# A change to a kernel

A Trainium2 kernel in raw Bass. Each change is traced through the code before it is run; then its result is given, and at the end why.

## The inputs

From the reference program:

~~~python
kernel_name = 'mk_conv_seq_d4_conv_nchw64_r4_4caf64'
~~~

The reference program's inputs, by name, type and shape:

~~~text
x: float32 [8, 16, 64, 64]
L0_conv_gn_w: float32 [16]
L0_conv_gn_b: float32 [16]
L0_conv_gate_w: float32 [16, 16]
L0_conv_gate_b: float32 [16]
L0_conv_upd_w: float32 [16, 16]
L0_conv_upd_b: float32 [16]
L1_conv_w1: float32 [96, 16]
L1_conv_g1: float32 [96]
L1_conv_b1: float32 [96]
L1_conv_m1: float32 [96]
L1_conv_v1: float32 [96]
L1_conv_wd: float32 [96, 1, 3, 3]
L1_conv_g2: float32 [96]
L1_conv_b2: float32 [96]
L1_conv_m2: float32 [96]
L1_conv_v2: float32 [96]
L1_conv_we: float32 [8, 16, 96]
L1_conv_g3: float32 [16]
L1_conv_b3: float32 [16]
L1_conv_m3: float32 [16]
L1_conv_v3: float32 [16]
L1_conv_wr: float32 [8, 16]
L1_conv_br: float32 [8]
L2_conv_w1: float32 [16, 16, 3, 3]
L2_conv_b1: float32 [16]
L2_conv_ow1: float32 [18, 16, 3, 3]
L2_conv_ob1: float32 [18]
L2_conv_g1: float32 [16]
L2_conv_be1: float32 [16]
L2_conv_w2: float32 [16, 16, 3, 3]
L2_conv_b2: float32 [16]
L2_conv_ow2: float32 [18, 16, 3, 3]
L2_conv_ob2: float32 [18]
L2_conv_g2: float32 [16]
L2_conv_be2: float32 [16]
L3_conv_centers1: float32 [16, 144]
L3_conv_gamma1: float32 [16]
L3_conv_beta1: float32 [16]
L3_conv_centers2: float32 [16, 144]
L3_conv_gamma2: float32 [16]
L3_conv_beta2: float32 [16]
~~~

## The kernel

This version passes the check below. Parts that the changes do not touch are left out, as marked.

~~~python
from contextlib import ExitStack
import numpy as np
import concourse.bass as bass
from concourse import mybir
F32 = mybir.dt.float32
I32 = mybir.dt.int32
BF16 = mybir.dt.bfloat16
ALU = mybir.AluOpType
ACT = mybir.ActivationFunctionType
AX = mybir.AxisListType
P = 128
B, C, H, W = 8, 16, 64, 64
N = H * W
CH = 512
NCH = N // CH
PIECE = N // 4
CR = CH // W
HID, NT = 96, B * 96 // P
Q = 32
NG3 = HID // Q
NGRP = B * NG3
E = 8
K = 9
PW = W + 2
PADN = PW * PW
XW = W + 4
XN = XW * XW
BLK = 16
BR = H // BLK
BPX = BR * W
QW = 16
NBK = 6
X0 = [0, 11, 22, 33, 44, 54]
WB = [11, 11, 10]
NU = len(WB)
HALO = 3
XQ = W + 2 * HALO
SLOTS = 4
NB = H // SLOTS
KR = K * SLOTS
ER = KR + 3
TW = 22
SX = W // 2
NM = NB // 2
GR = 2 * SLOTS
MROWS = GR + 2
KP = 16
ZROWS = 12
CHUNKS = [(0, 17), (17, 33), (33, 49), (49, 64)]
CHUNK_ROWS = 17
XLIM, YLIM, XMID = 1.5, 1.0, 0.5
EPS = 1e-5
D2_EPS = 1e-12
REACH = 67
SPAN = REACH + 1
NG = 5
VEC = {}
# ... lines 58 to 64 left out
NVEC = sum(w for _, w in VEC.values())
WREP = {}
# ... lines 67 to 70 left out
NWREP = sum(w for _, w in WREP.values())
CONST = {}
# ... lines 73 to 76 left out
NCONST = sum(w for _, w in CONST.values())
# ... lines 78 to 80 left out
    def put(name, value):
        o, w = CONST[name]
        c[:, o:o + w] = value
# ... lines 84 to 106 left out
def build(nc, x, const, entries, vectors, weights, offset_weights, out):
    with ExitStack() as ctx:
        SIZE = 53200
        arena = ctx.enter_context(nc.sbuf_tensor("arena", [P, SIZE], F32))
        taken = [0]
        def place(width, at=None):
            if at is None:
                at = taken[0]
                taken[0] += width
            assert at + width <= SIZE, (at, width)
            return at
        def ap(at, dims, p0=0, pn=P):
            return bass.AP(arena, at + p0 * SIZE, [[SIZE, pn]] + [list(d) for d in dims])
        def cols(at, n, p0=0, pn=P):
            return ap(at, [[1, n]], p0, pn)
        CON = place(NCONST)
        VE = place(NVEC)
        WR = place(NWREP)
        def con(name, i=0, n=None):
            o, w = CONST[name]
            return cols(CON + o + i, w if n is None else n)
        def vec(name, i=0, n=1, pn=P):
            o, _ = VEC[name]
            return cols(VE + o + i, n, 0, pn)
        SMALL = place(800)
        small_at = [SMALL]
        def small(n):
            small_at[0] += n
            assert small_at[0] <= SMALL + 800
            return small_at[0] - n
        MATS = place(2 * P + NT * P + NGRP * Q + NT * K * Q)
        W_GATE, W_UPD, W_HID = MATS, MATS + P, MATS + 2 * P
        W_OUT = W_HID + NT * P
        W_DIAG = W_OUT + NGRP * Q
        W_XS, W_WR = W_GATE, W_UPD
        W_CONV = [MATS, W_DIAG]
        W_S64 = [W_OUT, W_DIAG + 2 * K * Q]
        assert 2 * K * Q <= (2 + NT) * P and K * 64 <= NGRP * Q and 2 * K * Q + K * 64 <= NT * K * Q
        BIG = taken[0]
        T_HID = [place(N) for _ in range(NT)]
        T_PAD = [place(PADN) for _ in range(4)]
        XIN = place(N)
        XA = T_PAD[0]
        INS = ER * W
        GS = ER * TW
        RING = 4
        IN = BIG
        G = IN + 4 * INS
        YA = G + RING * 3 * GS
        assert YA + N <= XA
        SAMP = XA + XN
        SPAR = 2 * GR * K * SX
        SR = GR * K * SX
        SE = SAMP + 2 * SPAR
        ZB = SE + 2 * 3 * SX
        ZROW = NBK * 64
        ZC = ZB + ZROWS * ZROW
        ZCB = CHUNK_ROWS * C
        ZCS = NBK * ZCB
        place(0, ZC + 2 * ZCS)
        XT = SAMP
        RAW = YA
        D1 = SAMP + SPAR
        NATS = 4 * CH
        assert 8 * CH <= SPAR and 2 * NATS <= min(N, SPAR)
        PROJ = T_PAD[3] + PADN - 2 * CH
        xt_d = nc.dram_tensor("columns", [2, XQ, 4, H, C], F32, kind="Internal").ap()
        off_d = nc.dram_tensor("offsets", [2, B * KP, H, W], F32, kind="Internal").ap()
        batch_d = nc.dram_tensor("offsets_by_batch", [2, B, NB, INS], F32, kind="Internal").ap()
        flag_d = nc.dram_tensor("reach", [P, 8], F32, kind="Internal").ap()
        psum = ctx.enter_context(nc.psum_tensor("psum", [P, 8, CH], F32))
        def ps(bank, off, n, pn=P):
            return psum[0:pn, bank, off:off + n]
        def ps_q(quadrant, bank):
            return psum[quadrant * Q:(quadrant + 1) * Q, bank, 0:CH]
        def ps_t(half, bank, off, n):
            return psum[half * 64:(half + 1) * 64, bank, off:off + n]
        def ap_ps(bank, dims, off=0):
            return bass.AP(psum, bank * CH + off, [[8 * CH, P]] + [list(d) for d in dims])
        def sem(name):
            return ctx.enter_context(nc.semaphore(name))
# ... lines 188 to 219 left out
        s_zx, s_zv = sem("window_rows_spread"), sem("window_rows_spread_by_vector")
# ... lines 221 to 223 left out
        s_inx = [sem("even_x_offsets_loaded"), sem("odd_x_offsets_loaded")]
        s_iny = [sem("even_y_offsets_loaded"), sem("odd_y_offsets_loaded")]
        s_ar = [sem("even_offsets_arranged"), sem("odd_offsets_arranged")]
        s_u, s_nd, s_g = sem("offset_distances_ready"), sem("y_terms_ready"), sem("tent_products_ready")
        s_un, s_se = sem("samples_ready"), sem("samples_copied")
# ... lines 229 to 241 left out
        def conv_bank(m):
            return 4 if m % 2 == 0 else 0
        HALF = N // 2
        HALF_ROWS = H // 2 + 2
        def dw_bank(t, half):
            return 0 if t >= 4 and half == 1 else 4
        STAT, MV, GV, NC_ = small(6 * NCH), small(4), small(4), small(4)
        ROUT, ROUTL = small(B * E), small(B * E)
        BN = small(3 * NT)
        B2Q = small(2 * NG3)
        NBV = 2 * NT + 1 + NG3
        BV = small(NBV)
        S3, B3 = small(1), small(1)
        WDS = small(NT * K)
        XS = small(1)
        FM = small(4 * 4 * 8)
        FMAX = small(8)
        OB = small(2)
        OBQ = small(4)
        COUNT = small(1)
        ENTRY = small(6)
        LAST = small(1)
        C2 = small(2)
        T0, T1, T2, T3, T4, T5 = T_HID
        FSEL, FW = IN + 2 * INS, IN + 2 * INS + P
        FO = FW + P
        FN = FO + 2 * BPX
        FTY, FTX, FROW, FACC = (FN + (2 + i) * BPX for i in range(4))
        FSUM = G
        FCONV = FSUM + 2 * K
        assert FACC + BPX <= G and FCONV + 2 * K * P <= YA
        FALL = IN
        FKEY = FALL + P * 8
        FHIT = FKEY + K * BLK
        FATTR = FHIT + K * BLK
        FREACH = FATTR + 6 * K * BLK
        FNUMBER = FREACH + 2 * K * BLK
        FTAP = FNUMBER + K * BLK
        assert FNUMBER + 5 * K * BLK <= IN + 2 * INS
        REGION = 2 * CR
        RP = REGION + 2
        PAIRN = RP * PW
        SQ3 = BIG
        HS3 = SQ3 + max(XN, 4 * PAIRN)
        D3 = HS3 + max(PW, 4 * RP) * W
        XP3 = D3 + N
        OUT3 = XP3 + 4 * PAIRN
        assert OUT3 + N <= XA
        W_DT = [place(K * P, SAMP), place(K * P, SAMP + K * P)]
        JUNK = SAMP + 2 * K * P
        def xa_rows(ch):
            return ap(XA + (ch * CR + 2) * XW + 2, [[XW, CR], [1, W]])
        def pad_rows(buf, row, col):
            return ap(buf + row * PW + col, [[PW, CR], [1, W]])
        def loaded(eng, at, low, high):
            return eng.value_load(cols(at, 1, 0, 1).bitcast(I32), min_val=low, max_val=high)
        def in_rows(n):
            return ER if n in (0, NB - 1) else KR
        def in_at(n, axis):
            return IN + (n % 2 * 2 + axis) * INS
        def in_count(L, n):
            return 32 * (NB // 2 * L + n // 2 + 1)
        def arranged(L, n):
            return 16 * (26 * L + 3 * (n // 2 + 1) + (2 if n % 2 == 0 or n == NB - 1 else 0))
        def g_at(unit, d):
            return G + (unit % RING * 3 + d) * GS
        def z_at(row, blk):
            return ZB + (row - 1) % ZROWS * ZROW + blk * 64
        def fresh_rows(n):
            return (0 if n == 0 else SLOTS * n + 1), min(SLOTS * n + SLOTS + 1, H)
        def window_rows(n):
            first, end = fresh_rows(n)
            c = next(c for c, (a, b) in enumerate(CHUNKS) if a <= first < b)
            return c, ((0, 1), (1, end)) if n == 0 else ((first, end),)
        def spread_part(eng, c, a, b, i):
            return eng.tensor_scalar(ap(z_at(a, 0) + i * C, [[64, NBK], [ZROW, b - a], [1, C]]),
                                     ap(ZC + c % 2 * ZCS + (a - CHUNKS[c][0]) * C, [[ZCB, NBK], [C, b - a], [1, C]]),
                                     con("image4", i, 1), None, ALU.mult)
        SHARED = 2
        def row_parts(bank, s, rho, y, rows):
            return ((ap(YA + y * W + WB[0] * s, [[W, rows], [TW, 2], [1, WB[0]]]),
                     ap_ps(bank, [[SX, rows], [WB[0], 2], [1, WB[0]]], rho * SX)),
                    (ap(YA + y * W + 2 * TW + WB[2] * s, [[W, rows], [1, WB[2]]]),
                     ap_ps(bank, [[SX, rows], [1, WB[2]]], rho * SX + 2 * WB[0])))
        UNITS = NB * NU
        @block.sync
        def _(sp):
            for i in range(4):
                sp.dma_start(cols(XIN + i * PIECE, PIECE),
                             x.rearrange("b c h w -> (b c) (h w)")[:, i * PIECE:(i + 1) * PIECE]
                             ).then_inc(s_x[i], 16)
            sp.dma_start(cols(CON, NCONST), const).then_inc(s_const, 16)
            sp.dma_start(cols(VE, NVEC), vectors).then_inc(s_vec, 16)
            sp.dma_start(cols(WR, NWREP), weights).then_inc(s_wrep, 16)
            sp.wait_ge(s_padz, 1)
            for first in (0, W + HALO):
                for r in range(2):
                    sp.dma_start(bass.AP(xt_d.tensor, (r * XQ + first) * 4 * H * C, [[H * C, 4 * HALO], [1, H * C]]),
                                 cols(T_PAD[3], H * C, 0, 4 * HALO)).then_inc(s_zp, 16)
            def store_offsets(L, m):
                sp.wait_ge(s_d1, 4 * L + m + 1)
                for axis in range(2):
                    for h in range(2):
                        sp.dma_start(bass.AP(off_d.tensor, axis * B * KP * N + (2 * m + h) * CH,
                                             [[N, 2 * KP], [2 * KP * N, 4], [1, CH]]),
                                     ap(D1 + m % 2 * NATS, [[CH, 4], [1, CH]], 64 * axis + Q * h, Q)
                                     ).then_inc(s_ds[m], 16)
            def arrange_batch(L, n):
                sp.wait_ge(s_ds[min(SLOTS * n + SLOTS, H - 1) // BLK], 64 * (L + 1))
                def taps(ky, at, step, row, rows):
                    sp.dma_start(bass.AP(batch_d.tensor, n * INS + at, [[NB * INS, 2 * B], [step, 3], [1, rows * W]]),
                                 bass.AP(off_d.tensor, 3 * (ky + 1) * N + row * W,
                                         [[KP * N, 2 * B], [N, 3], [1, rows * W]])).then_inc(s_ar[n % 2], 16)
                for ky in (-1, 0, 1):
                    row = SLOTS * n - ky
                    first, end = max(row, 0), min(row + SLOTS, H)
                    at = 3 * (ky + 1) * SLOTS * W
                    taps(ky, at + (first - row) * W, SLOTS * W, first, end - first)
                    if first > row:
                        taps(ky, at, SLOTS * W, first, 1)
                    if end < row + SLOTS:
                        taps(ky, at + (end - row) * W, SLOTS * W, end - 1, 1)
                if n == 0:
                    taps(-1, KR * W, W, 0, 1)
                if n == NB - 1:
                    taps(1, KR * W, W, H - 1, 1)
            def load_batch(L, n):
                sp.wait_ge(s_ar[n % 2], arranged(L, n))
                if n >= 2:
                    sp.wait_ge(s_g, UNITS * L + NU * (n - 1))
                for axis, done in ((0, s_inx[n % 2]), (1, s_iny[n % 2])):
                    for r in range(2):
                        sp.dma_start(cols(in_at(n, axis), in_rows(n) * W, 64 * r, 64),
                                     bass.AP(batch_d.tensor, (axis * B + 4 * r) * NB * INS + n * INS,
                                             [[0, QW], [NB * INS, 4], [1, in_rows(n) * W]])).then_inc(done, 16)
            sp.wait_ge(s_c1, NCH * NT)
            sp.dma_start(cols(W_CONV[0], 2 * K * Q), offset_weights[0, :, 0:2 * K * Q]).then_inc(s_wc, 16)
            sp.wait_ge(s_proj, NCH)
            sp.dma_start(cols(W_S64[0], K * 64), offset_weights[0, :, 2 * K * Q:]).then_inc(s_ws, 16)
            for L in range(2):
                store_offsets(L, 0)
                arrange_batch(L, 0)
                arrange_batch(L, 1)
                load_batch(L, 0)
                load_batch(L, 1)
                store_offsets(L, 1)
                arrange_batch(L, 2)
                store_offsets(L, 2)
                arrange_batch(L, 3)
                load_batch(L, 2)
                store_offsets(L, 3)
                arrange_batch(L, 4)
                load_batch(L, 3)
                sp.wait_ge(s_am, L + 1)
                sp.dma_start(flag_d, cols(FMAX, 8)).then_inc(s_fd, 16)
                for n in range(4, NB):
                    if n + 1 < NB:
                        arrange_batch(L, n + 1)
                    load_batch(L, n)
                sp.wait_ge(s_fd, 16 * (L + 1))
                sp.wait_ge(s_g, UNITS * L + NU * (NB - 1))
                sp.dma_start(cols(FALL, P * 8, 0, 1),
                             flag_d.rearrange("p k -> (p k)").unsqueeze(0)).then_inc(s_fb, 16)
                sp.dma_start(cols(FNUMBER, 5 * K * BLK, 0, 1),
                             entries.rearrange("k q -> (k q)").unsqueeze(0)).then_inc(s_fb, 16)
                if L == 0:
                    sp.dma_start(cols(W_CONV[1], 2 * K * Q + K * 64), offset_weights[1]).then_inc(s_wc, 16)
            for ch in range(NCH):
                sp.wait_ge(s_res, ch + 1)
                sp.dma_start(out.rearrange("b c h w -> (b c) (h w)")[:, ch * CH:(ch + 1) * CH],
                             cols(OUT3 + ch * CH, CH)).then_inc(s_out, 16)
            sp.wait_ge(s_out, 16 * NCH)
        @block.vector
        def _(dve):
            v = nc.vector
            count = [0]
            def link(ins):
                count[0] += 1
                ins.then_inc(s_v, 1)
                dve.wait_ge(s_v, count[0])
            def channel_stats(src, arrived, count_, shift=None):
                for ch in range(NCH):
                    if ch % 2 == 0:
                        dve.wait_ge(arrived[ch // 2], count_)
                    ins = v.bn_stats(cols(STAT + 6 * ch, 6), cols(src + ch * CH, CH))
                link(ins)
                link(v.bn_aggr(cols(MV, 2), cols(STAT, 6 * NCH)))
                if shift is not None:
                    link(v.tensor_tensor(cols(MV, 1), cols(MV, 1), shift, ALU.add))
                v.scalar_tensor_tensor(cols(MV + 1, 1), cols(MV, 1), cols(MV, 1), cols(MV + 1, 1), ALU.mult,
                                       ALU.add).then_inc(s_stat, 1)
# ... lines 433 to 449 left out
            def by_image(at, name, width):
                o, _ = CONST["same_image"]
                return v.tensor_tensor(ap(at, [[width, B], [1, width]]),
                                       ap(WR + WREP[name][0], [[0, B], [1, width]]),
                                       ap(CON + o, [[C, B], [0, width]]), ALU.mult)
# ... lines 455 to 506 left out
            def clip_hidden(t, half):
                first, end = (0, HALF_ROWS) if half == 0 else (HALF_ROWS, PW)
                dve.wait_ge(s_relu, NCH * t + (5 if half == 0 else NCH))
                part = cols(T_PAD[t % 4] + first * PW, (end - first) * PW)
                v.tensor_scalar(part, part, 6.0, None, ALU.min).then_inc(s_clip, 1)
            def clip_depthwise(t, half):
                dve.wait_ge(s_dwa, 8 * t + 4 * half + 4)
                part = cols(T_HID[t] + half * HALF, HALF)
                v.tensor_scalar(part, part, 6.0, None, ALU.min).then_inc(s_hid, 1)
# ... lines 516 to 556 left out
            def copy_columns(L, g_):
                dve.wait_ge(s_tp, 8 * L + g_ + 1)
                v.tensor_copy(ap(XT + 4 * g_ * C, [[C, 4], [H // 2 * C, B], [1, C]]),
                              ap_ps(g_, [[P, 4], [C, B], [1, C]])).then_inc(s_xtv, 1)
            def bound_offsets(L, m):
                dve.wait_ge(s_cve, 16 * L + 4 * m + 4)
                if m >= 2:
                    dve.wait_ge(s_ds[m - 2], 64 * (L + 1))
                raw, d1 = RAW + m % 2 * NATS, D1 + m % 2 * NATS
                link(v.tensor_scalar(cols(d1, NATS), cols(raw, NATS), con("minus_limit"), con("limit"), ALU.max,
                                     ALU.min))
                v.tensor_tensor(ap(d1, [[W, 4 * 8], [1, W]], 0, 64), ap(d1, [[W, 4 * 8], [1, W]], 0, 64),
                                ap(CON + CONST["ramp"][0], [[0, 4 * 8], [1, W]], 0, 64), ALU.add).then_inc(s_d1, 1)
            def reach(L, m):
                ins = v.tensor_reduce(cols(FM + m * 32, 32), ap(RAW + m % 2 * NATS, [[W, 32], [1, W]]), AX.X, ALU.max,
                                      apply_absolute_value=True)
                ins.then_inc(s_red, 1)
                if m == 3:
                    dve.wait_ge(s_red, 4 * (L + 1))
                    v.tensor_reduce(cols(FMAX, 8), ap(FM, [[1, 8], [8, 16]]), AX.X, ALU.max).then_inc(s_am, 1)
            def batch(L, n):
                rows = in_rows(n)
                tx, ty = in_at(n, 0), in_at(n, 1)
                dve.wait_ge(s_u, NB * L + n + 1)
                link(v.tensor_scalar(cols(tx, rows * W), cols(tx, rows * W), 1.0, 1.0, ALU.min, ALU.subtract))
                for u in range(NU):
                    unit = NU * n + u
                    part = lambda at: ap(at + u * TW, [[W, rows], [1, 2 * WB[u]]])
                    term = lambda d: ap(g_at(unit, d), [[TW, rows], [1, 2 * WB[u]]])
                    dve.wait_ge(s_nd, UNITS * L + unit + 1)
                    v.scalar_tensor_tensor(term(0), term(0), 0.0, part(tx), ALU.min, ALU.mult)
                    v.scalar_tensor_tensor(term(1), term(1), 1.0, part(tx), ALU.subtract, ALU.mult)
                    v.scalar_tensor_tensor(term(2), part(ty), 0.0, part(tx), ALU.min, ALU.mult).then_inc(s_g, 1)
            def spread_windows(L, n):
                c, parts = window_rows(n)
                dve.wait_ge(s_zc[c % 2], 128 * L + 64 * (c // 2 + 1))
                dve.wait_ge(s_un, UNITS * L)
                for a, b in parts:
                    for i in (2, 3):
                        ins = spread_part(v, c, a, b, i)
                ins.then_inc(s_zv, 1)
            def add_shared_rows(L, j):
                dve.wait_ge(s_yc, NM * L + j + 1)
                for s in range(2):
                    for own, new in row_parts(4 + 2 * (j % 2) + s, s, 0, GR * j - 1, 2):
                        ins = v.tensor_tensor(own, own, new, ALU.add)
                ins.then_inc(s_yd, 1)
            def far_link(ins, last=False):
                ins.then_inc(s_fc, 1)
                if last:
                    dve.wait_ge(s_fc, dve.snap(far_chain) + 1)
                dve.reg_add(far_chain, far_chain, 1)
                if not last:
                    dve.wait_ge(s_fc, dve.snap(far_chain))
# ... lines 611 to 614 left out
            def far_block(L):
                every = lambda at, n: ap(at, [[K * BLK, n], [1, K * BLK]], 0, 1)
                far_link(v.tensor_reduce(cols(LAST, 1, 0, 1), every(FKEY, 1), AX.X, ALU.max))
                far_link(v.tensor_scalar(every(FHIT, 1), every(FKEY, 1), cols(LAST, 1, 0, 1), None, ALU.is_equal))
                v.tensor_tensor(every(FATTR, 4), every(FTAP, 4),
# ... lines 620 to 658 left out
                def tent_before_relu(dst, off, i):
                    far_link(v.tensor_scalar(cols(dst, BPX), cols(off, BPX), -1.0, step_at(i + 1), ALU.mult, ALU.add))
                    far_link(v.scalar_tensor_tensor(cols(dst, BPX), cols(off, BPX), step_at(i - 1), cols(dst, BPX),
                                                    ALU.subtract, ALU.min))
# ... lines 663 to 686 left out
            def far_samples(L):
                dve.wait_ge(s_fb, 32 * (L + 1))
                flat = lambda at: cols(at, K * BLK, 0, 1)
                both = cols(FREACH, 2 * K * BLK, 0, 1)
                for i, axis in enumerate((1, 0)):
                    for h in range(2):
                        ins = v.tensor_reduce(ap(FREACH + i * K * BLK + h * 8, [[BLK, K], [1, 8]], 0, 1),
                                              ap(FALL + (axis * 4 + h * 2) * 128, [[8, K], [1, 8], [128, 2]], 0, 1),
                                              AX.X, ALU.max)
                link(ins)
                link(v.tensor_scalar(flat(FREACH + K * BLK), flat(FREACH + K * BLK), XMID, None, ALU.subtract))
                link(v.tensor_scalar(cols(FATTR, 2 * K * BLK, 0, 1), both, REACH - 2.0, None, ALU.min))
                link(v.scalar_tensor_tensor(both, both, 1.0, cols(FATTR, 2 * K * BLK, 0, 1), ALU.is_gt, ALU.mult))
                link(v.tensor_scalar(both, both, 1.0, None, ALU.add))
                link(v.tensor_tensor(flat(FHIT), flat(FREACH), flat(FREACH + K * BLK), ALU.max))
                link(v.tensor_scalar(flat(FHIT), flat(FHIT), 1.0, None, ALU.is_gt))
                link(v.tensor_reduce(cols(LAST, 1, 0, 1), flat(FHIT), AX.X, ALU.add))
# ... lines 704 to 711 left out
            def distance_weights(L):
                o = WR + WREP[f"dt{L}"][0]
                link(v.tensor_scalar(cols(o, K * C), cols(o, K * C), -2.0, None, ALU.mult))
                v.tensor_tensor(ap(W_DT[L], [[P, K], [C, B], [1, C]]), ap(o, [[C, K], [0, B], [1, C]]),
                                ap(CON + CONST["same_image"][0], [[0, K], [C, B], [0, C]]),
                                ALU.mult).then_inc(s_dw3, 1)
                link(v.tensor_tensor_reduce(cols(JUNK, K * C), cols(WR + WREP[f"cn{L}"][0], K * C),
                                            cols(WR + WREP[f"cn{L}"][0], K * C), 1.0, 0.0, ALU.mult, ALU.add,
                                            cols(C2 + L, 1)))
            def layer2(L):
                bound_offsets(L, 0)
                for g_ in (1, 3, 5, 7):
                    copy_columns(L, g_)
                reach(L, 0)
                for m in (1, 2):
                    bound_offsets(L, m)
                    reach(L, m)
                for n in range(NB):
                    if n < SHARED:
                        spread_windows(L, n)
                    batch(L, n)
                    if n == 0:
                        bound_offsets(L, 3)
                        reach(L, 3)
                    j = n // 2 - 2
                    if n % 2 == 0 and j >= 1:
                        add_shared_rows(L, j)
                add_shared_rows(L, NM - 2)
# ... lines 740 to 750 left out
            def distance(L):
                dve.wait_ge(s_sq, L + 1)
                if L == 0:
                    sq = lambda dx: ap(SQ3 + XW + 1 + dx, [[XW, PW], [1, W]])
                    hs = ap(HS3, [[W, PW], [1, W]])
                else:
                    sq = lambda dx: ap(SQ3 + dx, [[PW, 4 * RP], [1, W]])
                    hs = ap(HS3, [[W, 4 * RP], [1, W]])
                link(v.tensor_tensor(hs, sq(0), sq(1), ALU.add))
                v.tensor_tensor(hs, hs, sq(2), ALU.add).then_inc(s_box, 1)
                for c in range(2):
                    for i in range(4):
                        dve.wait_ge(s_dp, NCH * L + 4 * c + i + 1)
                        v.tensor_scalar(cols(D3 + (2 * i + c) * CH, CH), ps(4 * c + i, 0, CH), cols(C2 + L, 1), D2_EPS,
                                        ALU.add, ALU.max).then_inc(s_d2, 1)
                    for i in range(4):
                        dve.wait_ge(s_dist, NCH * L + 4 * c + i + 1)
# ... lines 768 to 773 left out
            def copy_lower_borders():
                dve.wait_ge(s_hp, 2)
                for j in range(3):
                    ins = v.tensor_copy(ap(XP3 + (RP - 1) * PW + 1, [[PAIRN, 4], [1, W]], Q * j, Q),
                                        psum[Q * j:Q * (j + 1), 4 + j + 1, 4 * W:8 * W].rearrange(
                                            "p (i w) -> p i w", w=W))
                ins.then_inc(s_hv, 1)
# ... lines 781 to 791 left out
        def _(act):
            a = nc.scalar
            def deviation(n):
                act.wait_ge(s_var, n + 1)
                a.activation(cols(GV + 3, 1), cols(GV + 2, 1), ACT.Sqrt).then_inc(s_std, 1)
# ... lines 797 to 811 left out
            def hidden(t, chunks):
                if t == 3:
                    act.wait_ge(s_zp, 64)
                for ch in chunks:
                    act.wait_ge(s_c1, NCH * t + ch + 1)
                    a.activation(pad_rows(T_PAD[t % 4], ch * CR + 1, 1), ap_ps(ch % 4, [[W, CR], [1, W]]),
                                 ACT.Relu, bias=cols(BN + NT + t, 1), scale=cols(BN + t, 1)).then_inc(s_relu, 1)
            def depthwise_relu(t, half):
                for i in range(4):
                    act.wait_ge(s_dw, 8 * t + 4 * half + i + 1)
                    if t == NT - 1:
                        act.wait_ge(s_wo, 1)
                    a.activation(cols(T_HID[t] + half * HALF + i * CH, CH), ps(dw_bank(t, half) + i, 0, CH), ACT.Relu,
                                 bias=cols(B2Q + (4 * t + i) % NG3, 1)).then_inc(s_dwa, 1)
# ... lines 826 to 843 left out
            def copy_columns(L, g_):
                act.wait_ge(s_tp, 8 * L + g_ + 1)
                a.activation(ap(XT + 4 * g_ * C, [[C, 4], [H // 2 * C, B], [1, C]]),
                             ap_ps(g_, [[P, 4], [C, B], [1, C]]), ACT.Copy).then_inc(s_xta, 1)
            def copy_offsets(L, m):
                if m >= 2:
                    act.wait_ge(s_red, 4 * L + m - 1)
                    act.wait_ge(s_d1, 4 * L + m - 1)
                for i in range(4):
                    act.wait_ge(s_cv, 16 * L + 4 * m + i + 1)
                    a.activation(cols(RAW + m % 2 * NATS + i * CH, CH), ps(conv_bank(m) + i, 0, CH), ACT.Identity,
                                 bias=cols(OB + L, 1)).then_inc(s_cve, 1)
            def distances(L, n):
                act.wait_ge(s_inx[n % 2], in_count(L, n))
                tx = cols(in_at(n, 0), in_rows(n) * W)
                a.activation(tx, tx, ACT.Abs, bias=con("minus_q")).then_inc(s_u, 1)
            def y_terms(L, unit):
                n, u = divmod(unit, NU)
                if u == 0:
                    distances(L, n)
                    act.wait_ge(s_iny[n % 2], in_count(L, n))
                if unit >= RING:
                    act.wait_ge(s_un, UNITS * L + unit - RING + 1)
                part = ap(in_at(n, 1) + u * TW, [[W, in_rows(n)], [1, 2 * WB[u]]])
                term = lambda d: ap(g_at(unit, d), [[TW, in_rows(n)], [1, 2 * WB[u]]])
                a.activation(term(0), part, ACT.Copy, scale=-1.0)
                a.activation(term(1), part, ACT.Abs).then_inc(s_nd, 1)
            def copy_samples(L, unit):
                n, u = divmod(unit, NU)
                w, bank = WB[u], unit % 2 * 2
                act.wait_ge(s_un, UNITS * L + unit + 1)
                if n // 2 >= 2:
                    act.wait_ge(s_ct, NM * L + n // 2 - 1)
# ... lines 877 to 884 left out
            def copy_rows(L, j):
                rho = 1 if j == 0 else 2
                y = GR * j - 1 + rho
                act.wait_ge(s_ct, NM * L + j + 1)
                for s in range(2):
                    for own, new in row_parts(4 + 2 * (j % 2) + s, s, rho, y, min(GR * j + GR + 1, H) - y):
                        ins = a.activation(own, new, ACT.Copy)
                ins.then_inc(s_yc, 1)
# ... lines 893 to 956 left out
        def _(pe):
            t_ = nc.tensor
            def group_sums(n, mask):
                pe.wait_ge(s_stat, n + 1)
                t_.matmul(ps(0, 0, 2), con(mask), cols(MV, 2), start=True, stop=True).then_inc(s_grp, 1)
# ... lines 962 to 980 left out
            def hidden(t, chunks):
                for ch in chunks:
                    n = NCH * t + ch
                    if n >= 4:
                        pe.wait_ge(s_relu, n - 3)
                    t_.matmul(ps(ch % 4, 0, CH), cols(W_HID + t * P, P), cols(XIN + ch * CH, CH), start=True,
                              stop=True).then_inc(s_c1, 1)
            def route():
                pe.wait_ge(s_pool_w, 1)
                pe.wait_ge(s_relu, NCH * 2 + 5)
                t_.matmul(ps(0, 0, B * E), cols(W_XS, P), cols(W_WR, B * E), start=True, stop=True).then_inc(s_route, 1)
                pe.wait_ge(s_rl, 1)
            def depthwise(t, half):
                if t < 4 or half == 0:
                    if t + half > 0:
                        pe.wait_ge(s_dwa, 4 * (2 * t + half) if t < 5 else 36)
                elif t == 4:
                    pe.wait_ge(s_relu, NCH * NT)
# ... lines 999 to 1010 left out
            def project(half):
                for m in range(2 * NG3):
                    for j in range(4):
                        for pair in range(4):
                            n = 2 * NG3 * pair + m
                            t, i = divmod(n, 4)
                            ins = t_.matmul(ps_q(pair, 4 * (1 - half) + j), cols(W_OUT + n * Q, Q, Q * j, Q),
                                            cols(T_HID[t] + half * HALF + i * CH, CH, Q * j, Q), start=(m == 0),
                                            stop=(m == 2 * NG3 - 1))
                            if m == 2 * NG3 - 1 and pair == 3:
                                ins.then_inc(s_proj, 1)
# ... lines 1022 to 1037 left out
            for L in range(2):
                def convolve(m):
                    pe.wait_ge(s_xa, NCH * L + max(min(2 * m + 3, NCH), 4))
                    for t in range(K):
                        for i in range(4):
                            for axis in range(2):
                                for h in range(2):
                                    ins = t_.matmul(ps_q(2 * axis + h, conv_bank(m) + i),
                                                    cols(W_CONV[L] + (axis * K + t) * Q, Q, Q * i, Q),
                                                    ap(XA + (BLK * m + 8 * h + t // 3 + 1) * XW + t % 3 + 1,
                                                       [[XW, CR], [1, W]], Q * i, Q),
# ... lines 1049 to 1051 left out
                def turn_columns(g_):
                    for r in range(4 * g_, 4 * g_ + 4):
                        for half in range(2):
                            ins = t_.matmul(ps_t(half, g_, r % 4 * P, P), cols(XA + (half * H // 2 + r + 2) * XW + 2, W),
                                            con("ident"), start=True, stop=True)
                    ins.then_inc(s_tp, 1)
                def sample(unit):
                    n, u = divmod(unit, NU)
                    w, bank = WB[u], unit % 2 * 2
                    pe.wait_ge(s_g, UNITS * L + unit + 1)
                    if u == 0:
                        pe.wait_ge(s_zx, NB * L + n + 1)
                    if n < SHARED:
                        pe.wait_ge(s_zv, SHARED * L + n + 1)
                    if unit >= 2:
                        pe.wait_ge(s_se, UNITS * L + unit - 1)
                    rows_ = [p for p in range(SLOTS * n - 1, SLOTS * n + SLOTS + 1) if 0 <= p < H]
                    for p in rows_:
                        first = max(p - 1 - SLOTS * n, 0)
                        d0 = first - (p - 1 - SLOTS * n)
                        many = min(p + 1 - SLOTS * n, SLOTS - 1) - first + 1
                        for s in range(2):
                            for r in range(2):
                                window = cols(z_at(p, 2 * u + s), 64, 64 * r, 64)
                                ins = t_.matmul(ps_t(s, bank + r, first * K * w, many * K * w), window,
                                                ap(g_at(unit, d0) + first * TW + s * w,
                                                   [[GS + TW, many], [SLOTS * TW, K], [1, w]], 64 * r, 64),
                                                start=(p == rows_[0]), stop=(p == rows_[-1]), skip_group_check=True)
                                if (n, p) in ((0, 0), (NB - 1, H - 1)):
                                    ins = t_.matmul(ps_t(s, bank + r, KR * w, 3 * w), window,
                                                    ap(g_at(unit, 0 if n == 0 else 2) + KR * TW + s * w,
                                                       [[TW, 3], [1, w]], 64 * r, 64),
                                                    start=False, stop=(p == rows_[-1]), skip_group_check=True)
                    ins.then_inc(s_un, 1)
                def contract(j):
                    pe.wait_ge(s_se, UNITS * L + 2 * NU * (j + 1))
                    if j >= 2:
                        pe.wait_ge(s_yc, NM * L + j - 1)
                    if j >= 3:
                        pe.wait_ge(s_yd, (NM - 1) * L + j - 2)
                    for k in range(K):
                        for r in range(2):
                            for s in range(2):
# ... lines 1095 to 1100 left out
                                if (j, k // 3) in ((0, 0), (NM - 1, 2)):
                                    ins = t_.matmul(ps_t(r, bank, (1 if j == 0 else GR) * SX, SX), weights_,
                                                    cols(SE + (r * 3 + k % 3) * SX, SX, 64 * s, 64),
                                                    start=False, stop=(k == K - 1), skip_group_check=True)
# ... lines 1105 to 1150 left out
            def move_borders():
                pe.wait_ge(s_x3, 4)
                for row, step, at in ((REGION, 1, 0), (1, -1, 4 * W)):
                    for j in range(4):
                        if 0 <= j + step < 4:
                            ins = t_.matmul(psum[Q * (j + step):Q * (j + step + 1), 4 + j, at:at + 4 * W],
                                            cols(CON + CONST["ident"][0] + Q * j, Q, Q * j, Q),
                                            ap(XP3 + row * PW + 1, [[PAIRN, 4], [1, W]], Q * j, Q),
                                            start=True, stop=True)
                    ins.then_inc(s_hp, 1)
            def distances(L):
                def image(row, i, j):
                    if L == 0:
                        return ap(XA + (REGION * j + row + 1) * XW + 1, [[XW, CR], [1, W]], Q * i, Q)
                    return ap(XP3 + j * PAIRN + row * PW, [[PW, CR], [1, W]], Q * i, Q)
                def sums(row, i, j):
                    return cols(HS3 + ((REGION * j if L == 0 else RP * j) + row) * W, CH, Q * i, Q)
                for c in range(2):
                    for k in range(K):
                        for i in range(4):
                            for j in range(4):
                                at = image(CR * c + k // 3, i, j)
                                at = bass.AP(at.tensor, at.offset + k % 3, at.ap)
                                t_.matmul(ps_q(j, 4 * c + i), cols(W_DT[L] + k * P + Q * i, Q, Q * i, Q), at,
                                          start=(k == 0), stop=False)
# ... lines 1176 to 1185 left out
            for L in range(2):
                pe.wait_ge(s_dw3, L + 1)
                if L == 0:
                    pe.wait_ge(s_xa, 3 * NCH)
                else:
                    move_borders()
                    pe.wait_ge(s_ha, 1)
# ... lines 1193 to 1197 left out
        def _(pool):
# ... lines 1199 to 1202 left out
            g.memset(cols(W_OUT, NGRP * Q), 0.0).then_inc(s_woz, 1)
            def spread_windows(L, n):
                c, parts = window_rows(n)
                pool.wait_ge(s_zc[c % 2], 128 * L + 64 * (c // 2 + 1))
                if n >= 2:
                    pool.wait_ge(s_un, UNITS * L + NU * (n - 1))
                elif n < SHARED and L == 1:
                    pool.wait_ge(s_un, UNITS * L)
                for a, b in parts:
                    for i in range(2 if n < SHARED else 4):
                        ins = spread_part(g, c, a, b, i)
                ins.then_inc(s_zx, 1)
            def store_columns(L, part):
                first, end = ((0, 20), (20, 32))[part]
                groups = (3, 2) if part == 0 else (4, 4)
                pool.wait_ge(s_xta, 4 * L + groups[0])
                pool.wait_ge(s_xtv, 4 * L + groups[1])
                for half in range(2):
                    for r in range(2):
                        g.dma_start(bass.AP(xt_d.tensor, ((r * XQ + HALO) * 4 * H + half * H // 2 + first) * C,
                                             [[4 * H * C, W], [H * C, 4], [1, (end - first) * C]]),
                                     ap(XT + r * 4 * H // 2 * C + first * C, [[H // 2 * C, 4], [1, (end - first) * C]],
                                        64 * half, 64)).then_inc(s_xs[part], 16)
            def load_windows(L, c):
                if c < 2:
                    pool.wait_ge(s_xs[c], 64 * (L + 1))
                else:
                    pool.wait_ge(s_zx, NB * L + 4 * (c - 1))
                first, end = CHUNKS[c]
                for r in range(2):
                    for blk, many in ((0, NBK - 1), (NBK - 1, 1)):
                        g.dma_start(ap(ZC + c % 2 * ZCS + blk * ZCB, [[ZCB, many], [1, (end - first) * C]], 64 * r, 64),
                                     bass.AP(xt_d.tensor, ((r * XQ + X0[blk]) * 4 * H + first) * C,
                                             [[H * C, 4 * QW], [X0[1] * 4 * H * C, many], [1, (end - first) * C]])
                                     ).then_inc(s_zc[c % 2], 16)
            pool.wait_ge(s_zp, 64)
            for L in range(2):
                store_columns(L, 0)
                store_columns(L, 1)
                load_windows(L, 0)
                load_windows(L, 1)
                for n in range(NB):
                    spread_windows(L, n)
                    if n in (3, 7):
                        load_windows(L, (n + 1) // 4 + 1)
            pool.wait_ge(s_xa, 3 * NCH)
            g.memset(ap(XP3, [[PW, 4 * RP], [PW - 1, 2]]), 0.0)
            g.memset(ap(XP3 + 1, [[PAIRN, 4], [(RP - 1) * PW, 2], [1, W]]), 0.0).then_inc(s_cz, 1)
def layout(i):
# ... lines 1252 to 1255 left out
    def vec(name, value):
        o, w = VEC[name]
        vectors[:, o:o + w] = value.reshape(P, w)
    def wrep(name, value):
        o, w = WREP[name]
        weights[:, o:o + w] = value.reshape(P, w)
    per_channel = lambda a: np.tile(f(a), B)
# ... lines 1263 to 1269 left out
    by_tile = lambda a: np.tile(f(a), (B,) + (1,) * (f(a).ndim - 1)).reshape(NT, P, -1).transpose(1, 0, 2)
# ... lines 1271 to 1273 left out
    for name in ("g2", "b2", "m2", "v2"):
        vec(name + "q", np.tile(f(i["L1_conv_" + name]).reshape(NG3, Q).T, (P // Q, 1)))
    vec("br", np.tile(f(i["L1_conv_br"]), (P, 1)))
# ... lines 1277 to 1281 left out
    per_image = lambda a: np.tile(f(a), (B, 1))
# ... lines 1283 to 1286 left out
    wrep("we", np.tile(f(i["L1_conv_we"]).transpose(2, 0, 1).reshape(NG3, Q, E * C).transpose(1, 0, 2).reshape(Q, -1),
# ... lines 1288 to 1293 left out
        for axis in range(2):
# ... lines 1295 to 1303 left out
def kernel(**inputs):
# ... lines 1305 to 1311 left out
    args = [nc.dram_tensor(k, a.shape, F32, kind="ExternalInput").ap() for k, a in arrays.items()]
    args.append(nc.dram_tensor("out_0", (B, C, H, W), F32, kind="ExternalOutput").ap())
# ... lines 1314 to 1317 left out
~~~

## The check

Each version is built for the chip and then run in the instruction-level simulator with its race detector on. The run must end, and the outputs must be finite and agree with the reference within bounds. A version can fail by a data race, a semaphore race, a deadlock, NaN or inf, wrong values, a read of memory that it has not written, or a refusal by the build. The simulator fills memory that was never written with NaN and refuses most reads of bytes that still belong to an earlier tile.

## Change 1, to the kernel above

~~~diff
--- before.py
+++ after.py
@@ -300,7 +300,7 @@
         def in_at(n, axis):
             return IN + (n % 2 * 2 + axis) * INS
         def in_count(L, n):
-            return 32 * (NB // 2 * L + n // 2 + 1)
+            return 64 * (NB // 2 * L + n // 2 + 1)
         def arranged(L, n):
             return 16 * (26 * L + 3 * (n // 2 + 1) + (2 if n % 2 == 0 or n == NB - 1 else 0))
         def g_at(unit, d):
@@ -317,7 +317,6 @@
             return eng.tensor_scalar(ap(z_at(a, 0) + i * C, [[64, NBK], [ZROW, b - a], [1, C]]),
                                      ap(ZC + c % 2 * ZCS + (a - CHUNKS[c][0]) * C, [[ZCB, NBK], [C, b - a], [1, C]]),
                                      con("image4", i, 1), None, ALU.mult)
-        SHARED = 2
         def row_parts(bank, s, rho, y, rows):
             return ((ap(YA + y * W + WB[0] * s, [[W, rows], [TW, 2], [1, WB[0]]]),
                      ap_ps(bank, [[SX, rows], [WB[0], 2], [1, WB[0]]], rho * SX)),
@@ -365,15 +364,6 @@
                     taps(-1, KR * W, W, 0, 1)
                 if n == NB - 1:
                     taps(1, KR * W, W, H - 1, 1)
-            def load_batch(L, n):
-                sp.wait_ge(s_ar[n % 2], arranged(L, n))
-                if n >= 2:
-                    sp.wait_ge(s_g, UNITS * L + NU * (n - 1))
-                for axis, done in ((0, s_inx[n % 2]), (1, s_iny[n % 2])):
-                    for r in range(2):
-                        sp.dma_start(cols(in_at(n, axis), in_rows(n) * W, 64 * r, 64),
-                                     bass.AP(batch_d.tensor, (axis * B + 4 * r) * NB * INS + n * INS,
-                                             [[0, QW], [NB * INS, 4], [1, in_rows(n) * W]])).then_inc(done, 16)
             sp.wait_ge(s_c1, NCH * NT)
             sp.dma_start(cols(W_CONV[0], 2 * K * Q), offset_weights[0, :, 0:2 * K * Q]).then_inc(s_wc, 16)
             sp.wait_ge(s_proj, NCH)
@@ -382,22 +372,18 @@
                 store_offsets(L, 0)
                 arrange_batch(L, 0)
                 arrange_batch(L, 1)
-                load_batch(L, 0)
-                load_batch(L, 1)
                 store_offsets(L, 1)
                 arrange_batch(L, 2)
                 store_offsets(L, 2)
                 arrange_batch(L, 3)
-                load_batch(L, 2)
                 store_offsets(L, 3)
                 arrange_batch(L, 4)
-                load_batch(L, 3)
                 sp.wait_ge(s_am, L + 1)
                 sp.dma_start(flag_d, cols(FMAX, 8)).then_inc(s_fd, 16)
                 for n in range(4, NB):
                     if n + 1 < NB:
+                        sp.wait_ge(s_g, UNITS * L + NU * (n - 2))
                         arrange_batch(L, n + 1)
-                    load_batch(L, n)
                 sp.wait_ge(s_fd, 16 * (L + 1))
                 sp.wait_ge(s_g, UNITS * L + NU * (NB - 1))
                 sp.dma_start(cols(FALL, P * 8, 0, 1),
@@ -587,10 +573,12 @@
                     v.scalar_tensor_tensor(term(0), term(0), 0.0, part(tx), ALU.min, ALU.mult)
                     v.scalar_tensor_tensor(term(1), term(1), 1.0, part(tx), ALU.subtract, ALU.mult)
                     v.scalar_tensor_tensor(term(2), part(ty), 0.0, part(tx), ALU.min, ALU.mult).then_inc(s_g, 1)
+                    if u == 0 and n >= 2:
+                        spread_windows(L, n)
             def spread_windows(L, n):
                 c, parts = window_rows(n)
                 dve.wait_ge(s_zc[c % 2], 128 * L + 64 * (c // 2 + 1))
-                dve.wait_ge(s_un, UNITS * L)
+                dve.wait_ge(s_un, UNITS * L + NU * max(n - 1, 0))
                 for a, b in parts:
                     for i in (2, 3):
                         ins = spread_part(v, c, a, b, i)
@@ -727,7 +715,7 @@
                     bound_offsets(L, m)
                     reach(L, m)
                 for n in range(NB):
-                    if n < SHARED:
+                    if n < 2:
                         spread_windows(L, n)
                     batch(L, n)
                     if n == 0:
@@ -1061,8 +1049,7 @@
                     pe.wait_ge(s_g, UNITS * L + unit + 1)
                     if u == 0:
                         pe.wait_ge(s_zx, NB * L + n + 1)
-                    if n < SHARED:
-                        pe.wait_ge(s_zv, SHARED * L + n + 1)
+                    pe.wait_ge(s_zv, NB * L + n + 1)
                     if unit >= 2:
                         pe.wait_ge(s_se, UNITS * L + unit - 1)
                     rows_ = [p for p in range(SLOTS * n - 1, SLOTS * n + SLOTS + 1) if 0 <= p < H]
@@ -1206,10 +1193,10 @@
                 pool.wait_ge(s_zc[c % 2], 128 * L + 64 * (c // 2 + 1))
                 if n >= 2:
                     pool.wait_ge(s_un, UNITS * L + NU * (n - 1))
-                elif n < SHARED and L == 1:
+                elif L == 1:
                     pool.wait_ge(s_un, UNITS * L)
                 for a, b in parts:
-                    for i in range(2 if n < SHARED else 4):
+                    for i in range(2):
                         ins = spread_part(g, c, a, b, i)
                 ins.then_inc(s_zx, 1)
             def store_columns(L, part):
@@ -1228,6 +1215,7 @@
                     pool.wait_ge(s_xs[c], 64 * (L + 1))
                 else:
                     pool.wait_ge(s_zx, NB * L + 4 * (c - 1))
+                    pool.wait_ge(s_zv, NB * L + 4 * (c - 1))
                 first, end = CHUNKS[c]
                 for r in range(2):
                     for blk, many in ((0, NBK - 1), (NBK - 1, 1)):
@@ -1235,13 +1223,27 @@
                                      bass.AP(xt_d.tensor, ((r * XQ + X0[blk]) * 4 * H + first) * C,
                                              [[H * C, 4 * QW], [X0[1] * 4 * H * C, many], [1, (end - first) * C]])
                                      ).then_inc(s_zc[c % 2], 16)
+            def load_batch(L, n):
+                pool.wait_ge(s_ar[n % 2], arranged(L, n))
+                if n >= 2:
+                    pool.wait_ge(s_g, UNITS * L + NU * (n - 1))
+                for axis, done in ((0, s_inx[n % 2]), (1, s_iny[n % 2])):
+                    for half in range(2):
+                        for r in range(2):
+                            g.dma_start(cols(in_at(n, axis), in_rows(n) * W, 64 * r + 32 * half, 32),
+                                        bass.AP(batch_d.tensor, (axis * B + 4 * r) * NB * INS + n * INS,
+                                                [[0, QW // 2], [NB * INS, 4], [1, in_rows(n) * W]])).then_inc(done, 16)
             pool.wait_ge(s_zp, 64)
             for L in range(2):
                 store_columns(L, 0)
                 store_columns(L, 1)
                 load_windows(L, 0)
+                load_batch(L, 0)
                 load_windows(L, 1)
+                load_batch(L, 1)
                 for n in range(NB):
+                    if n >= 2:
+                        load_batch(L, n)
                     spread_windows(L, n)
                     if n in (3, 7):
                         load_windows(L, (n + 1) // 4 + 1)
~~~

### Trace

1. The hunks, in order.
   - `in_count` goes from 32 to 64 per batch; it governs waits on `s_inx` and `s_iny`.
   - The constant `SHARED = 2` is removed.
   - `load_batch` leaves the sync engine, with its waits on `s_ar[n % 2]` and `s_g` and its writes to the `IN` buffers.
   - The sync loop loses every `load_batch` call and gains `sp.wait_ge(s_g, UNITS * L + NU * (n - 2))` before `arrange_batch(L, n + 1)`.
   - Vector `batch` calls `spread_windows(L, n)` after unit 0 for n >= 2, and the `s_un` wait becomes n-dependent.
   - PE waits on `s_zv` for every n, with stride NB.
   - Pool spreads only i = 0, 1.
   - `load_windows` gains an `s_zv` wait.
   - Pool gets `load_batch` as four DMAs per axis, interleaved with its windows.

2. `in_count`. The new loop has `half` in 2 and `r` in 2, each DMA adding 16, so each axis gains 64 per batch. For L = 0, n = 2 the wait is 64 * (0 + 1 + 1) = 128, matching batches 0 and 2 on the even semaphore. For L = 1, n = 0 it is 64 * 9 = 576, after eight even batches. The count closes.

3. Data layout of the new DMAs. The destination is 32 partitions from 64r + 32half; the source is `[0, QW // 2], [NB * INS, 4]`, which is 8 * 4 = 32 rows. The old form repeated the same four rows 16 times, so half 1 repeats the same rows. Partition q*4 + b gets the same bytes as before. Plain float32 copies issued from Pool are legal.

4. Spreading split. Pool does i = 0, 1 and Vector i = 2, 3 for every n, in disjoint column groups `+ i * C`. Does Vector overwrite a Z slot that PE still reads? At n = 5 it waits `s_un` >= 3 * 4 = 12, so batches 0 to 3 are sampled, the same bound as Pool's `NU * (n - 1)`. PE waits `NB * L + n + 1` on `s_zv`: one increment for each of 16 values of n, whose spreads come from `layer2` at n = 0, 1 and from `batch` afterwards. The count closes.

5. Chunk reuse. Chunk 2 reuses the buffer of chunk 0. `load_windows(L, 2)` runs after n = 3 and waits for both `s_zx` and `s_zv` >= 16L + 4, so both readers of rows 0 to 16 are finished; n = 4 starts at row 17, chunk 1. Chunk 3 waits for 8 on each, likewise. The added line `pool.wait_ge(s_zv, NB * L + 4 * (c - 1))` closes this.

6. Can Pool and Vector block each other? Pool at n = 3 issues `load_batch(3)`, which needs `s_g` >= 6 (batches 0 and 1), spreads, then waits for `s_zv` >= 4. Vector reaches that in batch 3 unit 0, which needs load 3, already issued, and `s_un` >= 6, whose samples need spreads of n <= 1. At n = 15 the load needs `s_g` >= 42, batches up to 13. On sync, n = 4 waits for `s_g` >= 6 and n = 14 for 36, both reached with loads whose arrangements are already issued. No cycle appears.

7. Order at the start between sync and Pool. `arrange_batch(0, 0)` issues one tap for ky = -1, one for ky = 0, two for ky = 1 and the extra row: 5 * 16 = 80 on `s_ar[0]`. `arranged(0, 0)` = 16 * (3 + 2) = 80. `arrange_batch(0, 2)` adds 48 more to the same semaphore; `arranged(0, 2)` = 128.
   In the old sync order `load_batch(L, 0)` stood before `arrange_batch(L, 2)`, so the wait for 80 was passed before the next 48 could be issued. What holds them apart now?

8. Between the two arrangements sync executes `arrange_batch(0, 1)`, `store_offsets(0, 1)` with `s_d1` >= 2, and a wait on `s_ds[12 // 16]` = `s_ds[0]` >= 64, already met for batch 0. The Vector increment for `s_d1` = 2 comes from `bound_offsets(0, 1)`, which `layer2` runs before any `batch`; it waits for ScalarE's `s_cve`, not for Pool or `s_ar`. Nothing there depends on Pool having passed `pool.wait_ge(s_ar[0], 80)`.
   So the increments of batch 2 can arrive while those of batch 0 are outstanding. The Trainium skill's DMA page says two DMAs in flight sharing one semaphore can let an early wait pass on the later one's partial completions, and that nothing orders completions across the 16 engines. The wait for 80 may therefore be met by a mix, and `load_batch(0, 0)` could read `batch_d` before batch 0 has landed.

9. The same for odd batches. `arrange_batch(0, 3)` follows `store_offsets(0, 2)`, that is `s_d1` >= 3, again before any `batch` on Vector. Pool's wait for `arranged(0, 1)` = 48 on `s_ar[1]` is not ordered with it.
   Batch 4 differs against batch 0: `store_offsets(0, 3)` needs `bound_offsets(0, 3)`, which runs after `batch(0, 0)`, so load 0 is complete. Against load 2 it is unordered, since load 2 needs only its own arrangement and `s_g` >= 3.

10. Does the new `s_g` wait close the later trips? At n = 4 sync waits for `s_g` >= 6, batches 0 and 1, and issues arrangement 5 on `s_ar[1]`. The previous user of that semaphore is batch 3, whose load on Pool needs the same `s_g` >= 6 but waits first for `s_ar[1]` >= `arranged(0, 3)` = 96. Batches 0 and 1 do not consume load 3, so that wait can still be pending. At n = 10 the bound is 24, batches 0 to 7, while the semaphore's preceding load is 9. The bound is one same-parity batch short throughout.

11. The second layer. Pool's `load_batch(1, 0)` follows arrangement in layer 1, which follows Vector's later work, so the `IN` buffers are free of layer 0 readers. The pattern of steps 7 to 10 repeats with 26 * 16 added.

12. Removed `SHARED` could still be named in an omitted line; `sample` and both spreaders, as printed, no longer use it. Lines of `layer2`, `kernel` and others are partly left out.

13. Weighing. Counts, partition layout, window reuse and progress close. What remains open is `s_ar`: moving its wait from sync to Pool removed the program order that kept the next same-parity increments behind it, first seen with batches 0 and 2. A detector that checks which increments may meet a wait should report a semaphore race there, ahead of any data consequence. The residual doubt is that timing may hide it if only an observed mix counts.

Verdict before the run: it fails with a semaphore race (chance of passing: 17 in 100).

### Result

The version failed with a semaphore race.

~~~text
SemaphoreRace: SP (I-89) increments semaphore 167:even_offsets_arranged from 80 to 96 and is not ordered after Pool (I-11473)'s wait for it >= 80, which can be met by SP (I-74) (incremented it to 16), SP (I-75) (incremented it to 32), SP (I-76) (incremented it to 48), SP (I-77) (incremented it to 64), SP (I-78) (incremented it to 80) and also by SP (I-75) (incremented it to 32), SP (I-76) (incremented it to 48), SP (I-77) (incremented it to 64), SP (I-78) (incremented it to 80) and this update: on hardware the wait may pass after either.
~~~

## Trying a fix

Steps 7 and 8: SP (I-89), likely batch 2's first tap, moves even_offsets_arranged from 80 to 96 unordered with Pool (I-11473)'s wait. Steps 9 and 10 extend this to later batches. SP must await the previous same-parity arrangement itself; one wait in `arrange_batch` covers every call.

~~~diff
--- before.py
+++ after.py
@@ -347,4 +347,6 @@
                                      ).then_inc(s_ds[m], 16)
             def arrange_batch(L, n):
+                if n >= 2:
+                    sp.wait_ge(s_ar[n % 2], arranged(L, n - 2))
                 sp.wait_ge(s_ds[min(SLOTS * n + SLOTS, H - 1) // BLK], 64 * (L + 1))
                 def taps(ky, at, step, row, rows):
~~~

For n >= 2 each new increment now follows all increments the Pool wait counts, so it is safe even before Pool passes. At n = 0 and 1 of the second layer, `s_d1` follows every first-layer load. The new wait needs only SP's earlier DMAs, so it adds no cycle, and `arranged` closes at 26 per parity. The main risk is a second fault in left-out lines, perhaps one relying on the old order on SP. Chance of passing: 86 in 100.

The patched version passed the check.

By the code, from n = 2 on one same-parity arrangement finishes before the next is issued, and the passing run bears out that this cures the race; the patched version was not run on a chip. It gives up overlap between those arrangements. The cause's "one wait in `arrange_batch` covers every call" is too wide: n = 0 and 1 get no wait, and `s_d1` orders them in the second layer. Its "SP must await" is too strict: issuing the next arrangement only after Pool has passed its wait would also be safe. The added `s_g` wait stays; no run shows whether it is still needed.

## Why change 1 failed

The deciding rule is on the Trainium skill's DMA page: with two DMAs in flight on one semaphore, the later one's partial completions can fill the earlier wait. An increment that a wait did not count is safe once it is ordered after that wait or after the increments it counted. Before the change, `load_batch(L, 0)` stood on sync ahead of `arrange_batch(L, 2)`, which gave the first. A chip could load batch 0 from `batch_d` before a tap has landed.

The trace in hindsight. Steps 7 and 8 decided it. The run settles step 13's doubt: the checker reports possible mixes, not only observed ones. The further pairs of steps 9 and 10 were not reported, so the failing run does not confirm them, but they recount correctly: at n = 10 the `s_g` bound is 24, batches 0 to 7, while the preceding odd load is 9. The patched version covers them too, since arranging batch n waits for the arrangement of batch n - 2. Step 8's claim that nothing there depends on Pool rests partly on ScalarE and PE lines left out, which lead to `s_cve`; the message bears it out.

To carry over. When a semaphore wait moves from the queue that issues the DMAs to another engine, check what now keeps the next DMAs on that same semaphore from being issued before the wait is passed or the DMAs it counts have completed.
